# A change to a kernel

A Trainium2 kernel in raw Bass. Each change is traced through the code before it is run; then its result is given, and at the end why.

## The kernel

This version passes the check below. Parts that the changes do not touch are left out, as marked.

~~~python
from contextlib import ExitStack
import concourse.bass as bass
import numpy as np
from concourse import mybir
F32 = mybir.dt.float32
BF16 = mybir.dt.bfloat16
U8 = mybir.dt.uint8
I32 = mybir.dt.int32
U32 = mybir.dt.uint32
ALU = mybir.AluOpType
ACT = mybir.ActivationFunctionType
AX_X = mybir.AxisListType.X
T, D, G, DC = 64, 128, 6272, 96
P = 128
NC = G // P
KA = DC + 2
H0, DH0 = 4, 32
H1, DH1 = 16, 8
TOPK = 32
NEG = -1e30
FREQ = T + 1
RA = RB = 8
# ... lines 23 to 27 left out
NQ = H1 // SQ
GROUPS = [list(range(g, min(g + 4, NC))) for g in range(0, NC, 4)]
RING = 4
SLICE = 7
NSL = NC // SLICE
BANK = 512
SB0 = [(s, min(BANK, G - s)) for s in range(0, G, BANK)]
TWO_PI = 6.2831850
# ... lines 36 to 41 stand in the diff
BLOB_S = {"a_re": (P, D), "a_im": (P, D), "c_re": (P, D), "c_im": (P, D), "log_dt": (P, D),
          "turn0": (P, 1), "mask_h1": (P, H1)}
BLOB_M = {"film_w": (D, 4 * D), "wvT0": (D, DC), "g_in": (T, D), "b_in": (T, D), "g_out": (T, D), "b_out": (T, D),
          "gate": (P, 1), "sel_t": (P, T), "dft_x": (T, 2 * FREQ),
          "idft": (FREQ, 3 * T), "g_ffn": (D, 1), "b_ffn": (D, 1), "w1": (D, 4 * D), "b1T": (P, 4),
          "w2": (P, 4 * D), "eye_tri": (T, 2 * T), "gw1": (D, 32), "gb1": (32, 1), "gw2": (32, 32), "gb2": (32, 1),
          "u_w": (D, 32), "v_w": (D, 32), "conv": (D, 3), "out_w": (32, D), "iota8": (T, 8)}
BLOB_L = {"rgT": (D, 8), "moe_b1T": (P, 36),
          "wq1": (D, D), "wkT1": (D, KA), "wv1": (KA, D), "bq1": (D, 1), "scale1": (P, 1), "wo1": (P, NQ * D),
          "mask_q": (P, SQ), "sel_r": (P, P), "wk1": (KA, D), "rep_q": (P, KS), "wqT2": (D, D), "wkT2": (D, D), "wvT2": (D, D), "woT2": (D, D),
          "causal": (T, T), "mask_p": (P, 2), "wr": (D, 8), "norm_wT": (D, 8)}
BLOBS = {"blob_a": BLOB_A, "blob_s": BLOB_S, "blob_m": BLOB_M, "blob_l": BLOB_L}
ROWS = {0: {"film_b": 4 * D, "film_1": 4 * D, "out_b": D}, 32: {"moe_b2": 9 * D},
        64: {"e_mask": KA, "b2": D, "d_skip": D, "rb": 8, "bo1": D}}
ROWS_WIDTH = max(sum(t.values()) for t in ROWS.values())
def width(table):
    return sum(c for _, c in table.values())
def offsets(table):
    at, out = 0, {}
    for name, (r, c) in table.items():
        out[name] = (r, at, c)
        at += c
    return out
# ... lines 65 to 77 stand in the diff
q1_ps q1_bd qq1_ps qq1_bf ctx_bf v1_ps v1_sb
max_ps max_used negm1 fix_ps qq_fixed s1_ps p_ready pv_done acc_used z_part zt_ps o_ready y1_ps
qk2_ps q2_sb k2_bd v2_ps v2_bd s2_ps d2_ready p2_ready pT_ps pT_sb o2_ps o2_ready y2_ps
r6_ready h6_sb rt6_ps l6_max l6_exp e6_up_ps e6_gelu e6_gu e6_y_ps out_ready
# ... lines 82 to 85 left out
def perceiver_kernel(nc, dram, out):
    with ExitStack() as ctx:
        def sb(name, shape, dt=F32):
            return ctx.enter_context(nc.sbuf_tensor(name, shape, dt))
        S = {n: ctx.enter_context(nc.semaphore(n)) for n in SEMAPHORES}
        stack_ld = [ctx.enter_context(nc.semaphore(f"stack_ld{i}")) for i in range(2)]
        ld_ctxT = [ctx.enter_context(nc.semaphore(f"ld_ctxT{i}")) for i in range(4)]
        blob = {n: sb(n, [P, width(t)]) for n, t in BLOBS.items()}
        W = {}
        for bn, table in BLOBS.items():
            for n, (r, at, c) in offsets(table).items():
                W[n] = blob[bn][0:r, at:at + c]
# ... lines 98 to 103 left out
        onec = sb("onec", [P, 4 * T])
        one_at = {n: onec[part:part + 1, :] for part, table in ROWS.items() for n in table}
        ctxT = sb("ctxT", [P, G])
        ctxn = sb("ctxn", [P, NC * DC])
        scores = sb("scores", [P, 2 * G])
        late = sb("late", [P, G])
# ... lines 110 to 116 stand in the diff
                 late[:, 0:G // 2].bitcast(BF16)]
        kstack = [t[0:KS, a:a + G // 2].bitcast(BF16) for t, a in ((ctxn, 0), (moe_w1, 0), (ctxT, 0), (ctxT, G // 2))]
        e_gu = scores[:, G:G + 8 * 4 * P]
        e_dn = scores[:, G + 8 * 4 * P:G + 8 * 4 * P + 8 * 2 * D]
        gmask = ctxn[DC:DC + 1, 0:G // 4].bitcast(U8)
        tmask = sb("tmask", [P, 1], U8)
        st = sb("st", [T, 6]); mv = sb("mv", [T, 2]); ve = sb("ve", [T, 1]); rstd = sb("rstd", [T, 1])
        mhalf = sb("mhalf", [P, 1])
        x0 = sb("x0", [T, D]); xin = sb("xin", [T, D]); x0T = sb("x0T", [P, T])
        qq0 = sb("qq0", [KA, H0 * T])
        top = sb("top", [P, 2, TOPK])
# ... lines 128 to 134 stand in the diff
        xt2 = sb("xt2", [T, D]); nt = sb("nt", [T, D])
        nt2 = sb("nt2", [T, D]); x1 = sb("x1", [T, D]); uT = sb("uT", [P, T + 2])
        cumT = sb("cumT", [P, T]); g1 = sb("g1", [32, T]); ub = sb("ub", [32, T]); us = sb("us", [32, T])
        ge2 = sb("ge2", [32, T]); ge3 = sb("ge3", [32, T]); ge4 = sb("ge4", [32, T]); gpre = sb("gpre", [32, T]); rpre = sb("rpre", [T, 8])
# ... lines 139 to 144 left out
        mx = sb("mx", [P, 8, len(SB0)]); nm = sb("nm", [P, 8, 2])
        x4 = sb("x4", [T, D]); n4T = sb("n4T", [P, 2, T])
        q2 = sb("q2", [P, T]); m2 = sb("m2", [T, H1]); s2 = sb("s2", [T, H1])
        i2 = sb("i2", [T, H1]); ooT = sb("ooT", [P, T])
# ... lines 149 to 152 left out
        def carve(region, parts, *shapes):
            at, tiles = 0, []
            for shape in shapes:
                n = int(np.prod(shape))
                t = region[0:parts, at:at + n]
                if len(shape) > 1:
                    names = "abc"[:len(shape)]
                    t = t.rearrange(f"p ({' '.join(names)}) -> p {' '.join(names)}",
                                    **{k: v for k, v in zip(names, shape)})
                tiles.append(t)
                at += n
            assert at <= region.shape[1], (at, region.shape)
# ... lines 165 to 172 stand in the diff
        pre0, hid0, pab = carve(mid, P, (4 * T,), (4 * T,), (4 * D,))
        pa = pab[0:FREQ, 0:2 * D].rearrange("p (c d) -> p c d", c=2)
        pb = pab[0:FREQ, 2 * D:4 * D].rearrange("p (c d) -> p c d", c=2)
        y1 = xm
        pre, = carve(mid, P, (2, BANK))
        hid, krest = carve(probs, P, (9 * 4 * T,), (2, BANK))
        qbd, om = carve(ctxn[:, G // 2:], P, (H1, T), (2, SQ * T))
        qq1b_all, qst_all = carve(moe_w1[:, G // 2:], P, (H1 * T // 2,), (H1 * T // 2,))
        qrest, = carve(mid, P, (H1 * T,))
        qq1b, qst = qq1b_all[0:KA, :].bitcast(BF16), qst_all[0:KS, :].bitcast(BF16)
        o1, z1, zi, o2 = carve(mid, P, (NQ, T), (NQ, T), (NQ, T), (NQ, T))
# ... lines 184 to 195 stand in the diff
        @block.sync
# ... lines 197 to 210 stand in the diff
            sp.wait_ge(S["mask_row"], 4)
# ... lines 212 to 218 stand in the diff
            sp.dma_start(moe_w2, dram["moe_w2"]).then_inc(S["ld_w2"], 16)
            for m in range(H1 // 2):
                j = m // 2
                if m == 0:
                    sp.wait_ge(S["moe_y_ps"], 9)
                    sp.wait_ge(S["k_low"], len(SB0))
                elif m == 2:
                    sp.wait_ge(S["v1_ps"], len(SB0))
                    sp.wait_ge(S["ctx_bf"], 4)
                elif m % 2 == 0:
                    sp.wait_ge(S["s1_ps"], len(GROUPS) * (j - 1))
                slot = kstack[m % 4]
                if m < 4:
                    sp.dma_start(slot[48:64, :], dram["fill"][0:16, :].bitcast(BF16)).then_inc(stack_ld[j % 2], 16)
                    sp.dma_start(slot[SHIFT_ROW:SHIFT_ROW + 1, :], dram["fill"][16:17, :].bitcast(BF16)).then_inc(stack_ld[j % 2], 16)
                for row, kp, _ in STACK:
                    sp.dma_start(slot[row:row + PAIR, :], kpart[kp][PAIR * m:PAIR * (m + 1), :]).then_inc(stack_ld[j % 2], 16)
            sp.wait_ge(stack_ld[0], stack_count(2))
            sp.wait_ge(stack_ld[1], stack_count(3))
            sp.dma_start(e_gu, dram["e_gu"]).then_inc(S["ld_gu"], 16)
            sp.dma_start(e_dn, dram["e_dn"]).then_inc(S["ld_down"], 16)
            sp.wait_ge(S["out_ready"], 1)
            sp.dma_start(out, acc[:, 3, :]).then_inc(S["out_stored"], 16)
            sp.wait_ge(S["out_stored"], 16)
        @block.gpsimd
        def _(pool):
            chain = [0]
            def link(ins):
                chain[0] += 1
                ins.then_inc(S["pool_chain"], 1)
                pool.wait_ge(S["pool_chain"], chain[0])
            def rsqrt(n):
                pool.wait_ge(S["var_ready"], n)
# ... lines 252 to 271 stand in the diff
            tt(sar[:, :], sdt[:, :], W["a_re"], ALU.mult).then_inc(S["s4_theta"], 1)
            link(tt(sth[:, :], sdt[:, :], W["a_im"], ALU.mult))
            link(nc.gpsimd.tensor_scalar(stt_[:, :], sth[:, :], 1.0 / (2.0 * np.pi), 0.0, ALU.mult, ALU.add))
            for l in range(8):
                nc.gpsimd.tensor_scalar(turns[:, l, :], stt_[:, :], float(RB * l), 0.25, ALU.mult, ALU.add)
# ... lines 277 to 282 stand in the diff
            pool.wait_ge(S["s4_z"], 1)
            link(tt(g4[:, 4, :], smore[:, 0, :], smore[:, 1, :], ALU.mult))
            link(tt(g4[:, 5, :], smore[:, 0, :], smore[:, 2, :], ALU.mult))
            link(nc.gpsimd.tensor_scalar(g4[:, 6, :], g4[:, 4, :], 1.0, -1.0, ALU.mult, ALU.add))
            link(tt(g4[:, 7, :], g4[:, 6, :], W["a_re"], ALU.mult))
            link(tt(g4[:, 8, :], g4[:, 5, :], W["a_im"], ALU.mult))
            link(tt(g4[:, 9, :], g4[:, 7, :], g4[:, 8, :], ALU.add))
            link(tt(g4[:, 7, :], g4[:, 5, :], W["a_re"], ALU.mult))
            link(tt(g4[:, 8, :], g4[:, 6, :], W["a_im"], ALU.mult))
            link(tt(g4[:, 10, :], g4[:, 7, :], g4[:, 8, :], ALU.subtract))
            pool.wait_ge(S["s4_gain"], 1)
            link(tt(g4[:, 9, :], g4[:, 9, :], g4[:, 3, :], ALU.mult))
            link(tt(g4[:, 10, :], g4[:, 10, :], g4[:, 3, :], ALU.mult))
            link(tt(g4[:, 11, :], W["c_re"], g4[:, 9, :], ALU.mult))
            link(tt(g4[:, 12, :], W["c_im"], g4[:, 10, :], ALU.mult))
            link(tt(g4[:, 13, :], g4[:, 11, :], g4[:, 12, :], ALU.subtract))
            link(tt(g4[:, 11, :], W["c_re"], g4[:, 10, :], ALU.mult))
            link(tt(g4[:, 12, :], W["c_im"], g4[:, 9, :], ALU.mult))
            link(tt(g4[:, 14, :], g4[:, 11, :], g4[:, 12, :], ALU.add))
            nc.gpsimd.tensor_scalar(g4[0:64, 0, :], g4[0:64, 13, :], 2.0, 0.0, ALU.mult, ALU.add)
            nc.gpsimd.tensor_scalar(g4[64:128, 0, :], g4[64:128, 14, :], -2.0, 0.0, ALU.mult, ALU.add)
            nc.gpsimd.tensor_scalar(g4[0:64, 1, :], g4[0:64, 14, :], -2.0, 0.0, ALU.mult, ALU.add)
            link(nc.gpsimd.tensor_scalar(g4[64:128, 1, :], g4[64:128, 13, :], -2.0, 0.0, ALU.mult, ALU.add))
            pool.wait_ge(S["s4_sin"], 1)
            pool.wait_ge(S["s4_mag"], 1)
            al = g4[:, 0:1, :].to_broadcast([P, 8, D])
            be = g4[:, 1:2, :].to_broadcast([P, 8, D])
# ... lines 310 to 312 left out
            tt(s4p[:, :, :].rearrange("p d l -> p l d"), kint[:, 16:24, :], mags[:, 0:8, :], ALU.mult).then_inc(S["s4_pq"], 1)
            tt(s4q[:, :, :].rearrange("p d l -> p l d"), turns[:, 16:24, :], mags[:, 8:16, :], ALU.mult).then_inc(S["s4_pq"], 1)
            pool.wait_ge(S["ld_m"], 16)
# ... lines 316 to 321 stand in the diff
                a, b = ctx_cuts[i], ctx_cuts[i + 1]
                pool.wait_ge(ld_ctxT[i], 16)
                nc.gpsimd.tensor_scalar(ctx_bf[:, a:b], ctxT[0:KA, a:b], 1.0, 0.0, ALU.mult, ALU.add).then_inc(S["ctx_bf"], 1)
            def key_low(n):
                s, w = SB0[n]
                pool.wait_ge(S["k_mid"], n + 1)
                tt(kpart[2][:, s:s + w], krest[:, n % 2, 0:w], kpart[1][:, s:s + w], ALU.subtract).then_inc(S["k_low"], 1)
            done = 0
            for norm, keys in K_LOW:
                for n in range(done, keys):
                    key_low(n)
                if norm:
                    rsqrt(norm)
                done = keys
            for n in range(7, 11):
                rsqrt(n)
        @block.scalar
        def _(act):
            chain = [0]
            def link(ins):
                chain[0] += 1
                ins.then_inc(S["act_chain"], 1)
                act.wait_ge(S["act_chain"], chain[0])
# ... lines 345 to 350 stand in the diff
                last = A_(mags[:, 8 + l, :], sar[:, :], ACT.Exp, scale=float(l))
            link(A_(smore[:, 0, :], sar[:, :], ACT.Exp))
            last.then_inc(S["s4_mag"], 1)
            def evac_scores(n):
# ... lines 355 to 366 stand in the diff
                A_(ztop[:, k, :], top[:, k, :], ACT.Exp, bias=negm0[:, k:k + 1], accum_out=z0[:, k:k + 1])\
# ... lines 368 to 378 stand in the diff
                    if s >= 2:
                        act.wait_ge(S["slice_used"], s - 1)
                    slot = (s % 2) * 2 + k
# ... lines 382 to 391 stand in the diff
                s, w = SB0[n]
                act.wait_ge(S["k_ps"], n + 1)
                A_(kpart[0][:, s:s + w], A[:, n % 4, 0:w], ACT.Copy).then_inc(S["k_hi"], 1)
            def key_mid(n):
                s, w = SB0[n]
                act.wait_ge(S["k_rest"], n + 1)
                A_(kpart[1][:, s:s + w], krest[:, n % 2, 0:w], ACT.Copy).then_inc(S["k_mid"], 1)
# ... lines 399 to 406 left out
            A_(hid0[:, :], pre0[:, :], ACT.Gelu).then_inc(S["gelu0_ready"], 1)
# ... lines 408 to 410 left out
            A_(ge2[:, :], gpre[:, :], ACT.Exp, scale=-1.0).then_inc(S["g2_exp"], 1)
            keys_at("gla")
            act.wait_ge(S["route_pre"], 1)
            A_(rex[:, :], rpre[:, :], ACT.Exp, scale=-1.0).then_inc(S["route_exp"], 1)
            keys_at("moe")
            key_mid(len(SB0) - 1)
            for p in range(5):
                act.wait_ge(S["moe_pre"], p + 1)
                w = BANK if p < 4 else 256
                A_(hid[:, p * BANK:p * BANK + w], pre[:, p % 2, 0:w], ACT.Gelu).then_inc(S["moe_gelu"], 1)
            for b in range(V_GAP):
                act.wait_ge(S["v1_ps"], b + 1)
                A_(v1[:, 4 * b * D:(4 * b + 4) * D], B[b % 2][:, :], ACT.Copy).then_inc(S["v1_sb"], 1)
            act.wait_ge(S["qst_ps"], 1)
            A_(qst[:, :], A[0:KS, 2:4, :].rearrange("p a b -> p (a b)"), ACT.Copy).then_inc(S["qst_hi"], 1)
            act.wait_ge(S["qst_rest"], 1)
            A_(qst[64:KS, :], qrest[64:KS, :], ACT.Copy).then_inc(S["qst_mid"], 1)
            for b in range(V_GAP, 13):
                act.wait_ge(S["v1_ps"], b + 1)
                n = min(4, NC - 4 * b)
                A_(v1[:, 4 * b * D:(4 * b + n) * D], B[b % 2][:, 0:n * D], ACT.Copy).then_inc(S["v1_sb"], 1)
# ... lines 432 to 443 left out
            A_(p2[:, :, :], d2[:, :, :], ACT.Exp).then_inc(S["p2_ready"], 1)
            act.wait_ge(S["l6_max"], 1)
            A_(ex6[:, :], B[3][0:T, 0:8], ACT.Exp, bias=nm6[:, :], accum_out=z6[:, :]).then_inc(S["l6_exp"], 1)
            for p in range(4):
                act.wait_ge(S["e6_up_ps"], p + 1)
                src = A[:, p, :].rearrange("p (e u f t) -> p e u f t", e=2, u=2, f=2)[:, :, 0, :, :]
                A_(gl6[:, 2 * p:2 * p + 2, :, :], src, ACT.Gelu).then_inc(S["e6_gelu"], 1)
        @block.vector
        def _(dve):
# ... lines 453 to 455 left out
            def link(ins):
                chain[0] += 1
                ins.then_inc(S["vec_chain"], 1)
                dve.wait_ge(S["vec_chain"], chain[0])
            def layernorm(dst, src, signal=None, meanwhile=None):
                link(V.bn_stats(st[:, :], src))
                link(V.bn_aggr(mv[:, :], st[:, :]))
                V.tensor_scalar_add(ve[:, :], mv[:, 1:2], EPS_LN).then_inc(S["var_ready"], 1)
# ... lines 464 to 466 left out
                dve.wait_ge(S["rstd_ready"], norm[0])
# ... lines 468 to 481 left out
            V.tensor_tensor(q0bd[:, :].rearrange("p (h t) -> p h t", h=H0),
                            B[0][:, T:2 * T].unsqueeze(1).to_broadcast([P, H0, T]),
                            W["mask_h0"].unsqueeze(2).to_broadcast([P, H0, T]), ALU.mult).then_inc(S["q0_bd"], 1)
            dve.wait_ge(S["qq0_ps"], 1)
            V.tensor_copy(qq0[:, :], B[1][0:KA, 0:H0 * T]).then_inc(S["qq0_sb"], 1)
            layernorm(xin[:, :], x0[:, :])
            def chunk_max(n):
                k, (s, w) = n // len(SB0), SB0[n % len(SB0)]
                dve.wait_ge(S["scores_evac"], n + 1)
                for i in range(w // P):
                    c = s // P + i
                    last = V.max(cand[:, k, 8 * c:8 * c + 8], scores[:, k * G + c * P:k * G + (c + 1) * P])
                last.then_inc(S["scores_max"], 1)
            def top32(k):
                dve.wait_ge(S["scores_max"], len(SB0) * (k + 1))
                for r in range(TOPK // 8):
                    src = cand if r == 0 else cwork
                    link(V.max(top[:, k, 8 * r:8 * r + 8], src[:, k, :]))
                    if r < TOPK // 8 - 1:
                        link(V.match_replace(cwork[:, k, :], top[:, k, 8 * r:8 * r + 8], src[:, k, :], -3e38))
                tau = top[:, k, TOPK - 1:TOPK]
                V.tensor_scalar(negm0[:, k:k + 1], top[:, k, 0:1], -1.0, None, ALU.mult).then_inc(S["cand_ready"], 1)
                link(V.tensor_scalar(ge[:, :], cand[:, k, :], tau, None, ALU.is_ge))
                link(V.tensor_reduce(cnt[:, 2 * k:2 * k + 1], ge[:, :], AX_X, ALU.add))
                link(V.tensor_reduce(cnt[:, 2 * k + 1:2 * k + 2],
                                     ge[:, :].rearrange("p (c e) -> p c e", e=8)[:, :, 7], AX_X, ALU.add))
# ... lines 508 to 514 stand in the diff
                    link(V.tensor_scalar(g4[:, 14, :], stt_[:, :], 1.0, 0.25, ALU.mult, ALU.add))
                    link(V.tensor_scalar(g4[:, 13, :], g4[:, 14, :], ROUND, ROUND, ALU.add, ALU.subtract))
                    link(V.tensor_scalar(g4[:, 12, :], stt_[:, :], ROUND, ROUND, ALU.add, ALU.subtract))
                    link(V.tensor_tensor(smore[:, 3, :], g4[:, 14, :], g4[:, 13, :], ALU.subtract))
                    V.tensor_tensor(smore[:, 4, :], stt_[:, :], g4[:, 12, :], ALU.subtract).then_inc(S["s4_cs"], 1)
                    dve.wait_ge(S["s4_inv"], 1)
                    V.reciprocal(g4[:, 3, :], g4[:, 2, :]).then_inc(S["s4_gain"], 1)
            top32(0)
# ... lines 523 to 538 stand in the diff
            need_exact = dve.value_load(flag[0:1, 0:1], min_val=0, max_val=1)
            with dve.If(need_exact > 0):
                step = [0]
                def slow(ins):
# ... lines 543 to 548 stand in the diff
                        src = tile if r == 0 else late[:, :]
                        slow(V.max(top[:, k, 8 * r:8 * r + 8], src))
                        slow(V.match_replace(late[:, :], top[:, k, 8 * r:8 * r + 8], src, -3e38))
                    slow(V.tensor_scalar(late[:, :], late[:, :], -2e38, -1e36, ALU.is_gt, ALU.mult))
                    slow(V.tensor_tensor(tile, tile, late[:, :], ALU.add))
            V.tensor_scalar(negm0[:, :], top[:, :, 0], -1.0, None, ALU.mult).then_inc(S["topk_final"], 1)
            dve.wait_ge(S["topk_final"], 1)
            V.tensor_scalar(rz0[:, :], top[:, :, 0], -1.0, None, ALU.mult).then_inc(S["negm0"], 2)
            dve.wait_ge(S["ld_tmask"], 16)
# ... lines 558 to 574 stand in the diff
                    dve.wait_ge(S["ld_rows"], 16 * len(ROWS))
                    V.scalar_tensor_tensor(W["film_1"], W["film_b"], W["gate"][0:1, :], W["film_1"],
                                           ALU.mult, ALU.add).then_inc(S["film_row"], 1)
                    link(V.tensor_tensor(xin[:, :], xin[:, :], W["g_in"], ALU.mult))
                    link(V.tensor_tensor(xin[:, :], xin[:, :], W["b_in"], ALU.add))
            def key_rest(place):
                for n in range(*K_AT[place]):
                    s, w = SB0[n]
                    dve.wait_ge(S["k_hi"], n + 1)
                    if n >= 2:
# ... lines 585 to 592 stand in the diff
            link(V.tensor_tensor(sh[:, :], x0[:, :], B[1][0:T, 3 * D:4 * D], ALU.add))
            key_rest("film")
            dve.wait_ge(S["xf_ps"], 1)
            xf = B[2][0:FREQ, 0:2 * D].rearrange("p (c d) -> p c d", c=2)
            dve.wait_ge(S["kf_sb"], 1)
            V.tensor_tensor(pa[:, :, :], xf, kf[:, 0:1, :].to_broadcast([FREQ, 2, D]), ALU.mult)
            V.tensor_tensor(pb[:, :, :], xf, kf[:, 1:2, :].to_broadcast([FREQ, 2, D]), ALU.mult).then_inc(S["prod_ready"], 1)
            key_rest("xf")
            dve.wait_ge(S["y_ps"], 1)
# ... lines 602 to 608 left out
            dve.wait_ge(S["up0_ps"], 1)
            V.tensor_tensor(pre0[:, :].rearrange("p (c t) -> p c t", c=4), B[3][:, 0:4 * T].rearrange("p (c t) -> p c t", c=4),
                            W["b1T"].unsqueeze(2).to_broadcast([P, 4, T]), ALU.add).then_inc(S["pre0_ready"], 1)
# ... lines 612 to 688 left out
            V.tensor_tensor(qbd[:, :, :], q1[:, :].unsqueeze(1).to_broadcast([P, H1, T]),
                            W["mask_h1"].unsqueeze(2).to_broadcast([P, H1, T]), ALU.mult).then_inc(S["q1_bd"], 1)
            dve.wait_ge(S["qq1_ps"], 2)
            V.tensor_copy(qq1b[:, :], A[0:KA, 0:2, :].rearrange("p a b -> p (a b)")).then_inc(S["qq1_bf"], 1)
# ... lines 693 to 700 left out
            def shift_quad(j):
                dve.wait_ge(S["max_used"], 2 * len(SB0) * (j + 1))
# ... lines 703 to 716 left out
            for j in range(NQ):
# ... lines 718 to 721 left out
                dve.wait_ge(S["pv_done"], len(GROUPS) * (j + 1))
                for i in range(2):
                    V.tensor_tensor(om[:, i, :].rearrange("p (h t) -> p h t", h=SQ),
                                    B[i][:, 0:SQ * T].rearrange("p (h t) -> p h t", h=SQ),
                                    W["mask_q"].unsqueeze(2).to_broadcast([P, SQ, T]), ALU.mult).then_inc(S["acc_used"], 1)
# ... lines 727 to 741 left out
            V.tensor_tensor(kbd[:, :, :], B[3][:, T:2 * T].unsqueeze(1).to_broadcast([P, H1, T]),
                            W["mask_h1"].unsqueeze(2).to_broadcast([P, H1, T]), ALU.mult).then_inc(S["k2_bd"], 1)
            dve.wait_ge(S["v2_ps"], 1)
            V.tensor_tensor(vbd[:, :, :, :], B[0][:, 0:D].rearrange("p (q h c) -> p q h c", h=2, c=8),
                            W["mask_p"].unsqueeze(1).unsqueeze(3).to_broadcast([P, 8, 2, 8]), ALU.mult).then_inc(S["v2_bd"], 1)
# ... lines 747 to 755 left out
            V.tensor_copy(pT[:, :, :], A[:, 2, :].rearrange("p (q t) -> p q t", q=8)).then_inc(S["pT_sb"], 1)
            dve.wait_ge(S["o2_ps"], 1)
            V.tensor_tensor(oo[:, :].rearrange("p (h c) -> p h c", c=8), B[1][0:T, 0:D].rearrange("p (h c) -> p h c", c=8),
                            i2[:, :].unsqueeze(2).to_broadcast([T, H1, 8]), ALU.mult).then_inc(S["o2_ready"], 1)
# ... lines 760 to 767 left out
            V.scalar_tensor_tensor(ve[:, :], msq[:, 0:1], EPS_RMS, mv[:, 1:2], ALU.add, ALU.add).then_inc(S["var_ready"], 1)
            V.tensor_scalar_add(nt[:, :], u6[:, :], 0.0).then_inc(S["norm_ready"], 1)
            norm[0] += 1
            dve.wait_ge(S["rstd_ready"], norm[0])
# ... lines 772 to 776 left out
            V.tensor_tensor(h6e[:, :, :], h6T[:, :].unsqueeze(1).to_broadcast([P, 8, T]),
                            W["norm_wT"].unsqueeze(2).to_broadcast([P, 8, T]), ALU.mult).then_inc(S["h6_sb"], 1)
# ... lines 779 to 809 left out
        def _(pe):
            mm = nc.tensor.matmul
            idT = W["ident"][0:T, 0:T]
            def one(out_, lhsT, rhs, start=True, stop=True):
                return mm(out_, lhsT, rhs, start=start, stop=stop)
# ... lines 815 to 821 left out
            one(B[1][0:KA, 0:H0 * T], W["wkT0"], q0bd[:, :], stop=False)
            one(B[1][0:KA, 0:H0 * T], W["e_mask"], one_at["e_mask"], start=False).then_inc(S["qq0_ps"], 1)
            pe.wait_ge(S["qq0_sb"], 1)
            for n in range(2 * len(SB0)):
# ... lines 826 to 832 stand in the diff
                one(A[:, n % 4, 0:w], qq0[:, k * P:(k + 1) * P], ctxT[0:KA, s:s + w]).then_inc(S["scores_ps"], 1)
# ... lines 834 to 890 stand in the diff
                    if n >= 4:
                        pe.wait_ge(S["k_rest"], n - 3)
                    one(A[:, n % 4, 0:w], W["wk1"], ctxT[0:KA, s:s + w]).then_inc(S["k_ps"], 1)
            pe.wait_ge(S["kf_sb"], 1)
            pe.wait_ge(S["film_row"], 1)
            pe.wait_ge(S["flag_ps"], 1)
            pe.wait_ge(S["topk_final"], 1)
            one(B[1][0:T, :], one_at["film_b"][:, 0:T], W["film_1"], stop=False)
            pe.wait_ge(S["cT_sb"], 1)
            pe.wait_ge(S["wcf_sb"], 1)
            one(B[1][0:T, :], cT[:, :], wcf[:, :], start=False).then_inc(S["film_ps"], 1)
            pe.wait_ge(S["ld_l"], 16)
            project_keys("film")
            pe.wait_ge(S["xm_ready"], 1)
            for c in range(2):
                last = one(B[2][0:FREQ, c * D:(c + 1) * D], W["dft_x"][:, c * FREQ:(c + 1) * FREQ], xm2[:, :])
            last.then_inc(S["xf_ps"], 1)
            project_keys("xf")
            pe.wait_ge(S["prod_ready"], 1)
# ... lines 910 to 913 left out
            one(yo, W["idft"][:, 2 * T:], pa[:, 1, :], start=False).then_inc(S["y_ps"], 1)
# ... lines 915 to 920 left out
            last.then_inc(S["up0_ps"], 1)
# ... lines 922 to 951 left out
            one(B[3][0:T, 0:8], one_at["rb"][:, 0:T], W["rb"], start=False).then_inc(S["route_ps"], 1)
# ... lines 953 to 969 left out
            pe.wait_ge(S["k_rest"], len(SB0))
# ... lines 971 to 993 left out
            for i in range(2):
                one(A[0:KA, i, :], W["wkT1"], qbd[:, 8 * i:8 * i + 8, :].rearrange("p h t -> p (h t)")).then_inc(S["qq1_ps"], 1)
# ... lines 996 to 1132 left out
    for row, _, _ in STACK:
# ... lines 1134 to 1141 left out
def lay_out(i):
# ... lines 1143 to 1147 left out
    x0, a0, m0, x1, a1, m1 = ({k[len(s):]: v for k, v in i.items() if k.startswith(s)} for s in
# ... lines 1149 to 1171 left out
    w["wk1"] = np.concatenate([x1["Wk"], np.zeros((1, D), np.float32), x1["bk"][None]], 0)
    w["wv1"] = np.concatenate([x1["Wv"], np.zeros((1, D), np.float32), x1["bv"][None]], 0)
    w["scale1"] = over(x1["scale"], P).reshape(P, 1)
    w["wo1"] = np.concatenate([np.tile(x1["Wo"][32 * j:32 * j + 32], (4, 1)) for j in range(NQ)], 1)
# ... lines 1176 to 1178 left out
    w["wr"], w["norm_wT"] = m1["Wr"], m1["norm_w"].T
    out = {}
    for bn, table in BLOBS.items():
        a = np.zeros((P, width(table)), np.float32)
# ... lines 1183 to 1185 left out
    out["rows"] = np.zeros((3, ROWS_WIDTH), np.float32)
    for part, table in ROWS.items():
        at = 0
        for n, k in table.items():
            out["rows"][part // 32, at:at + k] = w[n]
            at += k
# ... lines 1192 to 1198 stand in the diff
    out["moe_w1"] = np.concatenate([m0["w1"].transpose(1, 0, 2).reshape(D, -1), m0["sw1"]], 1)
    out["moe_w2"] = np.concatenate([m0["w2"].reshape(32, P, D), m0["sw2"].reshape(4, P, D)], 0).transpose(1, 0, 2).reshape(P, -1)
    out["e_gu"] = np.concatenate([m1["Wg"], m1["Wu"]], 2).transpose(1, 0, 2).reshape(D, -1)
    out["e_dn"] = m1["Wd"].reshape(16, P, D).transpose(1, 0, 2).reshape(P, -1)
    return {k: np.ascontiguousarray(a) for k, a in out.items()}
def kernel(**inputs):
# ... lines 1205 to 1208 left out
    dram = {n: nc.dram_tensor(f"in_{n}", a.shape, mybir.dt.from_np(a.dtype), kind="ExternalInput").ap()
            for n, a in arrays.items()}
    out = nc.dram_tensor("out", (T, D), F32, kind="ExternalOutput").ap()
    perceiver_kernel(nc, dram, out)
    r = _run(nc, [{f"in_{n}": a for n, a in arrays.items()}], core_ids=[0])
    return r.results[0]["out"].reshape(1, T, D)
~~~

## The check

Each version is built for the chip and then run in the instruction-level simulator with its race detector on. The run must end, and the outputs must be finite and agree with the reference within bounds. A version can fail by a data race, a semaphore race, a deadlock, NaN or inf, wrong values, a read of memory that it has not written, or a refusal by the build. The simulator fills memory that was never written with NaN and refuses most reads of bytes that still belong to an earlier tile. The race detector takes semaphore waits and drains, with what follows from them, as order. Queue order serves between TensorE's matmuls and transposes, except in the row-tile case below; on another engine it does not order a compute instruction's write after an earlier compute instruction's read, whatever the distance. It also counts as data races, when nothing orders them, two engines on one PSUM bank and 32-partition quadrant, reads included; two matmuls from different row tiles of one tiling mode into one bank and quadrant; and two Pool instructions in which different Q7 cores both read or both write the same 16 partitions, the cores being counted from each operand's start partition. A wait on an engine's compute instruction covers its earlier compute instructions. Most reads of SBUF or PSUM bytes last written under another tensor's name are refused, padding included.

## Change 1, to the kernel above

~~~diff
--- before.py
+++ after.py
@@ -36,6 +36,8 @@
 ROUND = 1.5 * 2.0 ** 23
 K_AT = {"film": (0, 1), "xf": (1, 2), "y": (2, 4), "up": (4, 5), "mlp": (5, 8), "gla": (8, 10), "moe": (10, 13)}
 K_LOW = [(3, 2), (4, 4), (5, 4), (6, 9), (None, 13)]
+KF_AT = 4
+SIN_AT, TURNS_AT = 13, 7
 V_GAP = 5
 EPS_LN, EPS_RMS = 1e-5, 1e-6
 BLOB_A = {"x": (T, D), "ident": (P, P), "wq0": (D, D), "wkT0": (D, KA), "mask_h0": (P, H0)}
@@ -65,13 +67,13 @@
 SEMAPHORES = """
 tokT_ps tokT_sb norm_ready k_ps k_hi k_rest k_mid k_low qst_ps qst_hi qst_rest qst_mid qst_sb
 ld_a ld_s ld_m ld_l ld_rows ld_gmask ld_tmask ld_ctx ld_dft ld_w1 ld_w2 ld_gu ld_down out_stored
-var_ready rstd_ready ctx_aug mask_row
+var_ready rstd_ready mask_row
 q0_ps q0_bd qq0_ps qq0_sb
 scores_ps scores_evac scores_max cand_ready negm0 z0_ready sel0_ready
 rep_ready flag_ps topk_final e_ready w_ready slice_used attnT_ps attnT_sb
 dt_ready s4_theta s4_turns s4_sin s4_mag s4_pq m1_ps m1_sb kf_ps kf_sb
 s4_z s4_cs s4_inv s4_gain
-wcf_ps wcf_sb film_row cT_ps cT_sb film_ps xm_ready xf_ps prod_ready y_ps up0_ps
+wcf_ps wcf_sb film_row c2T_ps c2T_sb c2_ps c2_sb cT_ps cT_sb film_ps xm_ready xf_ps prod_ready y_ps up0_ps
 pre0_ready gelu0_ready mlp0_ps
 ut_ps ut_sb g1_ps g1_sb g2_ps g2_pre g2_exp glob_ready diag_ready blk1_ps
 route_ps route_pre route_exp moe_up_ps moe_pre moe_gelu moe_y_ps moe_acc
@@ -110,7 +112,6 @@
         probs = sb("probs", [P, RING * 1024])
         moe_w1 = sb("moe_w1", [P, 9 * 4 * D])
         moe_w2 = ctxn[:, 0:9 * 4 * D]
-        attnT = late[:, 0:NC * T]
         ctx_bf = late[0:KA, NC * T:NC * T + G // 2].bitcast(BF16)
         v1 = scores[:, 0:NC * D]
         kpart = [scores[:, G:G + G // 2].bitcast(BF16), scores[:, G + G // 2:2 * G].bitcast(BF16),
@@ -128,7 +129,8 @@
         cnt = sb("cnt", [P, 4]); bad = sb("bad", [P, 2]); flag = sb("flag", [1, 2], I32)
         flagf = sb("flagf", [1, 4])
         negm0 = sb("negm0", [P, 2]); ztop = sb("ztop", [P, 2, TOPK]); z0 = sb("z0", [P, 2]); rz0 = sb("rz0", [P, 2])
-        tmf = sb("tmf", [P, 1]); seln = sb("seln", [P, 2, T])
+        tmf = sb("tmf", [P, 1]); seln = sb("seln", [P, T]); rho = sb("rho", [P, 1])
+        c2T = sb("c2T", [DC, P]); c2 = sb("c2", [P, DC])
         cT = sb("cT", [DC, T]); wcf = probs[0:DC, RING * 1024 - 4 * D:RING * 1024];
         xm = sb("xm", [T, D]); xm2 = sb("xm2", [T, D]); kf = sb("kf", [FREQ, 2, D])
         sh = sb("sh", [T, D]); xt = sb("xt", [T, D]); hn = sb("hn", [T, D]); hT = sb("hT", [P, T])
@@ -165,8 +167,9 @@
             return tiles
         mid = sb("mid", [P, 2 * 2 * NC * 8])
         cand, cwork = carve(mid, P, (2, NC * 8), (2, NC * 8))
-        m1, dft_k = carve(late, P, (8, D), (RB * 2 * FREQ,))
-        s4p, s4q, g4, ge = carve(moe_w1, P, (D, RA), (D, RB), (16, D), (NC * 8,))
+        s4p, s4q, g4, _, ge = carve(moe_w1, P, (D, RA), (D, RB), (16, D), (16,), (NC * 8,))
+        m1, dft_k = carve(moe_w1[:, D * (RA + RB):], P, (8, D), (RB * 2 * FREQ,))
+        attnT, = carve(mid, P, (3, BANK))
         turns, kint = carve(late, P, (24, D), (24, D))
         mags, smore = carve(probs, P, (16, D), (5, D))
         sdt, sar, sth, stt_, q0bd = carve(scores[:, 2 * G - 6 * D:2 * G], P, (D,), (D,), (D,), (D,), (H0 * T,))
@@ -184,12 +187,13 @@
         kbd, d2_all, p2_all, pT = carve(probs, P, (H1, T), (H1, T), (H1, T), (8, T))
         d2, p2 = d2_all[0:T], p2_all[0:T]
         vbd, = carve(mid[:, 4 * NQ * T:], P, (8, 2, 8))
-        h6e, gl6, gu6 = carve(attnT, P, (8, T), (8, 2, T), (8, 2, T))
+        h6e, gl6, gu6 = carve(late, P, (8, T), (8, 2, T), (8, 2, T))
         u1 = v = n3 = n4 = hn
         h6, oo = nt2, nt2
         A = ctx.enter_context(nc.psum_tensor("A", [P, 4, BANK], F32))
         B = [ctx.enter_context(nc.psum_tensor(f"B{i}", [P, BANK], F32)) for i in range(4)]
         block = ctx.enter_context(nc.Block())
+        attn_bank = [B[2], B[3], A[:, 0, :], A[:, 1, :]]
         def chunk_cols(t, c):
             return t[:, c * P:(c + 1) * P]
         ctx_cuts = [0, 3 * BANK, 6 * BANK, 9 * BANK, G]
@@ -197,14 +201,13 @@
         def _(sp):
             sp.dma_start(blob["blob_a"][:, :], dram["blob_a"]).then_inc(S["ld_a"], 16)
             sp.dma_start(gmask, dram["gmask"]).then_inc(S["ld_gmask"], 16)
+            sp.dma_start(blob["blob_s"][:, :], dram["blob_s"]).then_inc(S["ld_s"], 16)
             for part, table in ROWS.items():
                 n = sum(table.values())
                 sp.dma_start(rows[part:part + 1, 0:n], dram["rows"][part // 32:part // 32 + 1, 0:n]).then_inc(S["ld_rows"], 16)
             for i in range(4):
                 a, b = ctx_cuts[i], ctx_cuts[i + 1]
-                sp.dma_start(ctxT[0:DC, a:b], dram["ctxT"][:, a:b]).then_inc(ld_ctxT[i], 16)
-                if i == 0:
-                    sp.dma_start(blob["blob_s"][:, :], dram["blob_s"]).then_inc(S["ld_s"], 16)
+                sp.dma_start(ctxT[0:KA, a:b], dram["ctxT"][:, a:b]).then_inc(ld_ctxT[i], 16)
             sp.dma_start(tmask[:, :], dram["tmask"]).then_inc(S["ld_tmask"], 16)
             sp.dma_start(blob["blob_m"][:, :], dram["blob_m"]).then_inc(S["ld_m"], 16)
             sp.dma_start(blob["blob_l"][:, :], dram["blob_l"]).then_inc(S["ld_l"], 16)
@@ -212,7 +215,7 @@
             sp.dma_start(ctxn[:, :], dram["ctxn"]).then_inc(S["ld_ctx"], 16)
             sp.wait_ge(S["s4_pq"], 2)
             sp.dma_start(dft_k, dram["dft_k"]).then_inc(S["ld_dft"], 16)
-            sp.wait_ge(S["m1_ps"], 1)
+            sp.wait_ge(S["kf_ps"], 1)
             sp.wait_ge(S["rep_ready"], 1)
             sp.dma_start(moe_w1[:, :], dram["moe_w1"]).then_inc(S["ld_w1"], 16)
             sp.wait_ge(S["cT_ps"], 1)
@@ -252,20 +255,7 @@
                 nc.gpsimd.tensor_tensor(rstd[:, :], ve[:, :], mhalf[0:T, :], ALU.pow).then_inc(S["rstd_ready"], 1)
                 pool.wait_ge(S["rstd_ready"], n)
             link(nc.gpsimd.memset(mhalf[:, :], -0.5))
-            for i in range(4):
-                a, b = ctx_cuts[i], ctx_cuts[i + 1]
-                nc.gpsimd.memset(ctxT[DC:KA, a:b], 1.0).then_inc(S["ctx_aug"], 1)
-            pool.wait_ge(S["ctx_aug"], 4)
             rsqrt(1)
-            pool.wait_ge(S["ld_gmask"], 16)
-            for i in range(4):
-                a, b = ctx_cuts[i], ctx_cuts[i + 1]
-                pool.wait_ge(S["ctx_aug"], i + 1)
-                nc.gpsimd.tensor_scalar(ctxT[DC:DC + 1, a:b], gmask[:, a:b], -1.0, -NEG, ALU.add, ALU.mult)\
-                    .then_inc(S["mask_row"], 1)
-                pool.wait_ge(S["mask_row"], i + 1)
-                if i == 0:
-                    rsqrt(2)
             tt = nc.gpsimd.tensor_tensor
             pool.wait_ge(S["dt_ready"], 1)
             pool.wait_ge(S["ld_s"], 16)
@@ -277,6 +267,7 @@
                 nc.gpsimd.tensor_scalar(turns[:, 8 + l, :], stt_[:, :], float(RB * l), 0.0, ALU.mult, ALU.add)
                 last = nc.gpsimd.tensor_scalar(turns[:, 16 + l, :], stt_[:, :], float(l), W["turn0"], ALU.mult, ALU.add)
             last.then_inc(S["s4_turns"], 1)
+            rsqrt(2)
             link(tt(g4[:, 0, :], W["a_re"], W["a_re"], ALU.mult))
             link(tt(g4[:, 1, :], W["a_im"], W["a_im"], ALU.mult))
             tt(g4[:, 2, :], g4[:, 0, :], g4[:, 1, :], ALU.add).then_inc(S["s4_inv"], 1)
@@ -316,6 +307,7 @@
             for j in range(3):
                 nc.gpsimd.tensor_scalar(diag[:, j, :], W["ident"], W["conv"][:, j:j + 1], 0.0, ALU.mult, ALU.add)\
                     .then_inc(S["diag_ready"], 1)
+            pool.wait_ge(S["s4_pq"], 2)
             pool.wait_ge(S["topk_final"], 1)
             pool.wait_ge(S["mask_row"], 4)
             for i in range(4):
@@ -345,6 +337,11 @@
             A_ = nc.scalar.activation
             act.wait_ge(S["ld_s"], 16)
             A_(sdt[:, :], W["log_dt"], ACT.Exp).then_inc(S["dt_ready"], 1)
+            act.wait_ge(S["ld_gmask"], 16)
+            for i in range(4):
+                a, b = ctx_cuts[i], ctx_cuts[i + 1]
+                act.wait_ge(ld_ctxT[i], 16)
+                A_(ctxT[DC:DC + 1, a:b], gmask[:, a:b], ACT.Copy, scale=-NEG, bias=NEG).then_inc(S["mask_row"], 1)
             act.wait_ge(S["s4_theta"], 1)
             for l in range(8):
                 A_(mags[:, l, :], sar[:, :], ACT.Exp, scale=float(RB * l))
@@ -355,12 +352,12 @@
                 k, (s, w) = n // len(SB0), SB0[n % len(SB0)]
                 act.wait_ge(S["scores_ps"], n + 1)
                 A_(scores[:, k * G + s:k * G + s + w], A[:, n % 4, 0:w], ACT.Copy).then_inc(S["scores_evac"], 1)
-            for n in range(4):
+            for n in range(SIN_AT):
                 evac_scores(n)
             act.wait_ge(S["s4_cs"], 1)
             A_(turns[:, :, :], kint[:, :, :], ACT.Sin, scale=TWO_PI).then_inc(S["s4_sin"], 1)
             A_(smore[:, 1:3, :], smore[:, 3:5, :], ACT.Sin, scale=TWO_PI).then_inc(S["s4_z"], 1)
-            for n in range(4, 2 * len(SB0)):
+            for n in range(SIN_AT, 2 * len(SB0)):
                 evac_scores(n)
             for k in range(2):
                 act.wait_ge(S["negm0"], k + 1)
@@ -368,11 +365,10 @@
                     .then_inc(S["z0_ready"], 1)
             act.wait_ge(S["s4_pq"], 2)
             act.wait_ge(S["topk_final"], 1)
-            banks = [list(range(b, min(b + 8, NC))) for b in range(0, NC, 8)]
             def evac_attn(b):
                 act.wait_ge(S["attnT_ps"], b + 1)
-                a, n = banks[b][0], len(banks[b])
-                A_(attnT[:, a * T:(a + n) * T], B[2 + b % 2][:, 0:n * T], ACT.Copy).then_inc(S["attnT_sb"], 1)
+                n = len(GROUPS[b]) * P
+                A_(attnT[:, b % 3, 0:n], attn_bank[b % 4][:, 0:n], ACT.Copy).then_inc(S["attnT_sb"], 1)
             done = 0
             for s in range(NSL):
                 for k in range(2):
@@ -382,10 +378,10 @@
                     A_(probs[:, slot * 896:(slot + 1) * 896],
                        scores[:, k * G + s * 896:k * G + (s + 1) * 896], ACT.Exp, bias=negm0[:, k:k + 1])\
                         .then_inc(S["e_ready"], 1)
-                while s >= 1 and done < len(banks) and banks[done][-1] < SLICE * (s - 1):
+                while s >= 1 and GROUPS[done][-1] < SLICE * (s - 1):
                     evac_attn(done)
                     done += 1
-            while done < len(banks):
+            while done < len(GROUPS):
                 evac_attn(done)
                 done += 1
             def key_hi(n):
@@ -508,7 +504,7 @@
                 link(V.tensor_tensor(bad[:, k:k + 1], cnt[:, 2 * k:2 * k + 1], cnt[:, 2 * k + 1:2 * k + 2], ALU.add))
             for n in range(len(SB0)):
                 chunk_max(n)
-                if n == 1:
+                if n == TURNS_AT - 1:
                     dve.wait_ge(S["s4_turns"], 1)
                     link(V.tensor_scalar(kint, turns, ROUND, ROUND, ALU.add, ALU.subtract))
                     link(V.tensor_tensor(kint, turns, kint, ALU.subtract))
@@ -523,16 +519,8 @@
             for n in range(len(SB0), 2 * len(SB0)):
                 chunk_max(n)
             top32(1)
-            dve.wait_ge(S["m1_ps"], 1)
-            for q in range(2):
-                V.tensor_tensor(m1[:, 4 * q:4 * q + 4, :].rearrange("p g (d b) -> p (g d) b", b=RB),
-                                A[:, q, :].rearrange("p (g d b) -> p (g d) b", g=4, b=RB),
-                                W["mask_h1"].unsqueeze(1).unsqueeze(3).to_broadcast([P, 4, H1, RB])
-                                .rearrange("p g d b -> p g d b"), ALU.mult).then_inc(S["m1_sb"], 1)
             dve.wait_ge(S["scores_evac"], 2 * len(SB0))
             V.tensor_scalar_add(rz0[:, :], bad[:, :], 0.0).then_inc(S["rep_ready"], 1)
-            dve.wait_ge(S["kf_ps"], 1)
-            V.tensor_copy(kf[:, :, :], A[0:FREQ, 3, 0:2 * D].rearrange("p (c d) -> p c d", c=2)).then_inc(S["kf_sb"], 1)
             dve.wait_ge(S["flag_ps"], 1)
             link(V.tensor_reduce(flagf[:, 0:1], B[1][0:1, 0:2], AX_X, ALU.add))
             link(V.tensor_scalar(flag[:, 0:1], flagf[:, 0:1], float(2 * P * TOPK), None, ALU.is_gt))
@@ -543,6 +531,7 @@
                     step[0] += 1
                     ins.then_inc(S["vec_slow"], 1)
                     dve.wait_ge(S["vec_slow"], step[0])
+                dve.wait_ge(S["s4_pq"], 2)
                 for k in range(2):
                     tile = scores[:, k * G:(k + 1) * G]
                     for r in range(TOPK // 8):
@@ -558,17 +547,29 @@
             link(V.tensor_copy(tmf[:, :], tmask[:, :]))
             dve.wait_ge(S["z0_ready"], 2)
             link(V.reciprocal(rz0[:, :], z0[:, :]))
+            link(V.tensor_tensor(rho[:, :], z0[:, 1:2], rz0[:, 0:1], ALU.mult))
             link(V.tensor_scalar(rz0[:, :], rz0[:, :], tmf[:, :], 1.0 / H0, ALU.mult, ALU.mult))
             dve.wait_ge(S["ld_m"], 16)
-            for k in range(2):
-                V.tensor_scalar(seln[:, k, :], W["sel_t"], rz0[:, k:k + 1], None, ALU.mult).then_inc(S["sel0_ready"], 1)
+            V.tensor_scalar(seln[:, :], W["sel_t"], rz0[:, 1:2], None, ALU.mult).then_inc(S["sel0_ready"], 1)
             for s in range(NSL):
+                e = [probs[:, ((s % 2) * 2 + k) * 896:((s % 2) * 2 + k + 1) * 896] for k in range(2)]
                 for k in range(2):
                     dve.wait_ge(S["e_ready"], 2 * s + k + 1)
-                    slot = (s % 2) * 2 + k
-                    e = probs[:, slot * 896:(slot + 1) * 896]
-                    V.scalar_tensor_tensor(e, scores[:, k * G + s * 896:k * G + (s + 1) * 896],
-                                           top[:, k, TOPK - 1:TOPK], e, ALU.is_ge, ALU.mult).then_inc(S["w_ready"], 1)
+                    last = V.scalar_tensor_tensor(e[k], scores[:, k * G + s * 896:k * G + (s + 1) * 896],
+                                                  top[:, k, TOPK - 1:TOPK], e[k], ALU.is_ge, ALU.mult)
+                link(last)
+                V.scalar_tensor_tensor(e[0], e[0], rho[:, :], e[1], ALU.mult, ALU.add).then_inc(S["w_ready"], 1)
+                if s == 0:
+                    dve.wait_ge(S["m1_ps"], 1)
+                    for q in range(2):
+                        V.tensor_tensor(m1[:, 4 * q:4 * q + 4, :].rearrange("p g (d b) -> p (g d) b", b=RB),
+                                        A[:, q, :].rearrange("p (g d b) -> p (g d) b", g=4, b=RB),
+                                        W["mask_h1"].unsqueeze(1).unsqueeze(3).to_broadcast([P, 4, H1, RB])
+                                        .rearrange("p g d b -> p g d b"), ALU.mult).then_inc(S["m1_sb"], 1)
+                if s == KF_AT:
+                    dve.wait_ge(S["kf_ps"], 1)
+                    V.tensor_copy(kf[:, :, :], A[0:FREQ, 3, 0:2 * D].rearrange("p (c d) -> p c d", c=2))\
+                        .then_inc(S["kf_sb"], 1)
                 if s == 2:
                     dve.wait_ge(S["wcf_ps"], 1)
                     V.tensor_scalar(wcf[:, :], A[0:DC, 2, :], W["gate"][0:DC, :], None, ALU.mult).then_inc(S["wcf_sb"], 1)
@@ -585,8 +586,12 @@
                         dve.wait_ge(S["k_low"], n - 1)
                     V.tensor_tensor(krest[:, n % 2, 0:w], A[:, n % 4, 0:w], kpart[0][:, s:s + w], ALU.subtract)\
                         .then_inc(S["k_rest"], 1)
+            dve.wait_ge(S["c2T_ps"], 1)
+            V.tensor_copy(c2T[:, :], B[0][0:DC, 0:P]).then_inc(S["c2T_sb"], 1)
+            dve.wait_ge(S["c2_ps"], 1)
+            V.tensor_copy(c2[:, :], B[1][:, 0:DC]).then_inc(S["c2_sb"], 1)
             dve.wait_ge(S["cT_ps"], 1)
-            V.tensor_copy(cT[:, :], B[0][0:DC, 0:T]).then_inc(S["cT_sb"], 1)
+            V.tensor_copy(cT[:, :], B[0][0:DC, P:P + T]).then_inc(S["cT_sb"], 1)
             dve.wait_ge(S["film_ps"], 1)
             link(V.tensor_tensor(xm[:, :], xin[:, :], B[1][0:T, 0:D], ALU.mult))
             V.tensor_tensor(xm2[:, :], xm[:, :], B[1][0:T, D:2 * D], ALU.add).then_inc(S["xm_ready"], 1)
@@ -826,7 +831,6 @@
                 k, (s, w) = n // len(SB0), SB0[n % len(SB0)]
                 if k == 0 and s in ctx_cuts:
                     pe.wait_ge(ld_ctxT[ctx_cuts.index(s)], 16)
-                    pe.wait_ge(S["ctx_aug"], ctx_cuts.index(s) + 1)
                     pe.wait_ge(S["mask_row"], ctx_cuts.index(s) + 1)
                 if n >= 4:
                     pe.wait_ge(S["scores_evac"], n - 3)
@@ -834,57 +838,63 @@
             pe.wait_ge(S["ld_m"], 16)
             pe.wait_ge(S["scores_evac"], 2 * len(SB0))
             one(A[0:DC, 2, :], W["wvT0"], W["film_w"]).then_inc(S["wcf_ps"], 1)
+            pe.wait_ge(S["rep_ready"], 1)
+            one(B[1][0:1, 0:2], onec[:, 0:1], bad[:, :]).then_inc(S["flag_ps"], 1)
             pe.wait_ge(S["s4_pq"], 2)
             for g in range(8):
                 last = one(A[:, g // 4, (g % 4) * P:(g % 4 + 1) * P],
                            s4p[:, 16 * g:16 * g + 16, :].rearrange("p d l -> p (d l)"),
                            s4q[:, 16 * g:16 * g + 16, :].rearrange("p d l -> p (d l)"))
             last.then_inc(S["m1_ps"], 1)
-            pe.wait_ge(S["ld_dft"], 16)
-            pe.wait_ge(S["m1_sb"], 2)
-            for ri_ in range(2):
-                o = A[0:FREQ, 3, ri_ * D:(ri_ + 1) * D]
-                for bb in range(RB):
-                    last = one(o, dft_k[:, (bb * 2 + ri_) * FREQ:(bb * 2 + ri_ + 1) * FREQ],
-                               m1[:, :, :].rearrange("p g (d b) -> p b (g d)", b=RB)[:, bb, :],
-                               start=(bb == 0), stop=(bb == RB - 1 and ri_ == 1))
-                if ri_ == 0:
-                    last = one(o, one_at["d_skip"][:, 0:FREQ], W["d_skip"], start=False)
-            last.then_inc(S["kf_ps"], 1)
-            pe.wait_ge(S["rep_ready"], 1)
-            one(B[1][0:1, 0:2], onec[:, 0:1], bad[:, :]).then_inc(S["flag_ps"], 1)
-            pe.wait_ge(S["sel0_ready"], 2)
+            def spectrum():
+                pe.wait_ge(S["ld_dft"], 16)
+                pe.wait_ge(S["m1_sb"], 2)
+                for ri_ in range(2):
+                    o = A[0:FREQ, 3, ri_ * D:(ri_ + 1) * D]
+                    for bb in range(RB):
+                        last = one(o, dft_k[:, (bb * 2 + ri_) * FREQ:(bb * 2 + ri_ + 1) * FREQ],
+                                   m1[:, :, :].rearrange("p g (d b) -> p b (g d)", b=RB)[:, bb, :],
+                                   start=(bb == 0), stop=(bb == RB - 1 and ri_ == 1))
+                    if ri_ == 0:
+                        last = one(o, one_at["d_skip"][:, 0:FREQ], W["d_skip"], start=False)
+                last.then_inc(S["kf_ps"], 1)
             pe.wait_ge(S["ld_ctx"], 16)
-            banks = [list(range(b, min(b + 8, NC))) for b in range(0, NC, 8)]
             def values(b):
                 pe.wait_ge(S["attnT_sb"], b + 1)
-                for c in banks[b]:
-                    last = one(B[0][0:DC, 0:T], ctxn[:, c * DC:(c + 1) * DC], attnT[:, c * T:(c + 1) * T],
+                for i, c in enumerate(GROUPS[b]):
+                    last = one(B[0][0:DC, 0:P], ctxn[:, c * DC:(c + 1) * DC], attnT[:, b % 3, i * P:(i + 1) * P],
                                start=(c == 0), stop=(c == NC - 1))
-                if b == len(banks) - 1:
-                    last.then_inc(S["cT_ps"], 1)
-            for c in range(NC):
-                s, i = divmod(c, SLICE)
-                if i == 0:
-                    pe.wait_ge(S["w_ready"], 2 * s + 2)
-                b = c // 8
-                if c % 8 == 0 and b >= 2:
-                    pe.wait_ge(S["attnT_sb"], b - 1)
-                for k in range(2):
-                    slot = (s % 2) * 2 + k
-                    last = one(B[2 + b % 2][:, (c % 8) * T:(c % 8 + 1) * T],
-                               probs[:, slot * 896 + i * P:slot * 896 + (i + 1) * P], seln[:, k, :],
-                               start=(k == 0), stop=(k == 1))
-                if c in (banks[b][-1],) and i == SLICE - 1:
-                    last.then_inc(S["attnT_ps"], 1)
-                    pe.nop().then_inc(S["slice_used"], 1)
-                elif c == banks[b][-1]:
-                    last.then_inc(S["attnT_ps"], 1)
-                elif i == SLICE - 1:
-                    last.then_inc(S["slice_used"], 1)
-                if c == banks[b][-1] and b >= 1:
-                    values(b - 1)
-            values(len(banks) - 1)
+                if b == len(GROUPS) - 1:
+                    last.then_inc(S["c2T_ps"], 1)
+            for b, cs in enumerate(GROUPS):
+                if b == 2:
+                    pe.wait_ge(S["m1_sb"], 2)
+                if b >= 4:
+                    pe.wait_ge(S["attnT_sb"], b - 3)
+                for i, c in enumerate(cs):
+                    s = c // SLICE
+                    if c % SLICE == 0:
+                        pe.wait_ge(S["w_ready"], s + 1)
+                    last = nc.tensor.transpose(attn_bank[b % 4][:, i * P:(i + 1) * P],
+                                               probs[:, (s % 2) * 2 * 896 + (c % SLICE) * P:(s % 2) * 2 * 896 + (c % SLICE + 1) * P],
+                                               W["ident"])
+                    if c == cs[-1]:
+                        last.then_inc(S["attnT_ps"], 1)
+                    if c % SLICE == SLICE - 1:
+                        (pe.nop() if c == cs[-1] else last).then_inc(S["slice_used"], 1)
+                if b >= 2:
+                    values(b - 2)
+                if b == 3:
+                    spectrum()
+            values(len(GROUPS) - 2)
+            values(len(GROUPS) - 1)
+            pe.wait_ge(S["flag_ps"], 1)
+            pe.wait_ge(S["topk_final"], 1)
+            pe.wait_ge(S["c2T_sb"], 1)
+            nc.tensor.transpose(B[1][:, 0:DC], c2T[:, :], W["ident"][0:DC, 0:DC]).then_inc(S["c2_ps"], 1)
+            pe.wait_ge(S["c2_sb"], 1)
+            pe.wait_ge(S["sel0_ready"], 1)
+            one(B[0][0:DC, P:P + T], c2[:, :], seln[:, :]).then_inc(S["cT_ps"], 1)
             def project_keys(place):
                 for n in range(*K_AT[place]):
                     s, w = SB0[n]
@@ -1192,7 +1202,7 @@
     out["dft_k"] = w["dft_k"]
     out["fill"] = np.concatenate([np.zeros((16, G // 2), np.uint32), np.full((1, G // 2), 0x3F803F80, np.uint32)], 0).view(np.float32)
     c = i["ctx_768"][0]
-    out["ctxT"] = c.T
+    out["ctxT"] = np.concatenate([c.T, np.zeros((1, G), np.float32), np.ones((1, G), np.float32)], 0)
     out["ctxn"] = c.reshape(NC, P, DC).transpose(1, 0, 2).reshape(P, -1)
     out["gmask"] = i["mask_BxS2_bf1"].view(np.uint8).reshape(1, G)
     out["tmask"] = dup(i["mask_BxS_bf1"].view(np.uint8).reshape(T, 1))
~~~

### Trace

1. Hunks in order.
 - Constants `KF_AT`, `SIN_AT`, `TURNS_AT`. Semaphore `ctx_aug` goes; `c2T_ps/sb` and `c2_ps/sb` come.
 - `attnT` moves from `late` to `mid` as (3, 512). `seln` shrinks to [P, T]. `rho`, `c2T`, `c2` are new.
 - `m1` and `dft_k` move from `late` to `moe_w1`, with a 16-word gap before `ge`. `h6e, gl6, gu6` are carved from `late`. `attn_bank` = B2, B3, A0, A1.
 - SP: `blob_s` is loaded earlier, `ctxT` loads 98 rows, and `moe_w1` waits on `kf_ps`.
 - Pool: memsets and mask row removed, `rsqrt(2)` later, an `s4_pq` wait before `ctx_bf`.
 - ACT: writes the mask row; Sin after 13 evacuations; attention evacuated by `GROUPS`.
 - DVE: turns at n == 6; m1 and kf copies inside the slice loop; an `s4_pq` wait in the exact branch; a combine with `rho`; copies of c2T and c2.
 - PE: flag earlier, fp32 transposes, `spectrum()` at b == 3, c2T → c2 → cT. Host: `ctxT` gains rows of zeros and ones.

2. Mask row. The DMA writes `ctxT[0:KA, a:b]`; ACT waits `ld_ctxT[i]` and `ld_gmask`, then writes row 96 with `scale=-NEG, bias=NEG`: mask 1 gives 0, mask 0 gives -1e30, as before. Row 97 holds ones from the host. The start partition 96 is legal. PE waits both `ld_ctxT` and `mask_row`. `gmask` lies in `ctxn`, whose load waits `mask_row` 4. This closes.

3. Does moving `rsqrt(2)` block anything? After `rsqrt(1)` Pool needs `dt_ready` and `ld_s`, then gives `s4_theta` and `s4_turns`; no other printed wait on DVE precedes it. DVE sits in its second layernorm until then and reaches `chunk_max(6)` afterwards, by which time `s4_turns` is set. ACT evacuates 0..12 before `s4_cs`; DVE needs only `scores_evac` 7. Then `s4_z` and `s4_gain` flow to Pool. No cycle.
 `sdt`..`stt_` lie in the last 768 columns of `scores`, first rewritten at evacuation n = 24 or later. ACT has waited `s4_cs` by then, and `s4_cs` follows the reads of `stt_`. ACT's own `sar` reads end at `link(A_(smore[:, 0, :]...))`. This closes too.

4. `moe_w1` columns: s4p 0..1024, s4q ..2048, g4 2048..4096, gap ..4112, ge 4112..4504 of 4608. m1 covers 2048..3072. dft_k has 8·2·65 = 1040 columns, 3072..4112, ending exactly at `ge`.
 g4 is last read by Pool before `s4_pq`; the dft DMA waits `s4_pq` 2, and m1 is written after `m1_ps`, whose matmuls wait `s4_pq`. The `moe_w1` load waits `kf_ps` (dft_k, m1 read) and `rep_ready` (ge finished). No overlap in time.

5. `late`: turns and kint (0..6144) are read by Pool up to `s4_pq`. The exact branch waits `s4_pq` before writing `late`, and `ctx_bf` (3136..6272) waits it also. kpart[2] follows on Pool. The old `m1_ps` wait used to give this order; the new waits replace it.

6. `mid`: attnT takes 1536 of 1568 words over `cand`/`cwork`. ACT waits `topk_final`, later than `top32(1)`. The later `pab` and `pre0` writes follow `c2T_ps` on DVE, after all reads of attnT. Closed.

7. Arithmetic. e0·(z1/z0)+e1, then `seln` scaled by `rz0[:, 1:2]` (mask/(4·z1)), gives e0/z0+e1/z1. `link(last)` orders both masked products before the in-place combine; `rho` is linked before `rz0` is rewritten. The transpose gives [g, p]; `ctxn.T @ attnT` gives c2T [96, 128]; its transpose gives c2 [128, 96]; `c2.T @ seln` gives cT [96, 64]. Shapes and dtypes fit, and each group fits one bank.

8. PSUM. A0/A1 first hold m1; b == 2 waits `m1_sb` 2. For b ≥ 4, `attnT_sb` b-3 frees bank b-4. The c2T group in B0 is uninterrupted, since spectrum is in A3 and flag in B1. A2 is read by DVE for wcf while PE works in other banks. cT goes into B0 after `c2T_sb`; c2 goes into B1 after `topk_final`, later than the flag read; film into B1 after `c2_sb`. `project_keys` reuses A only after `values(12)` waited on every evacuation, and `kf_sb` precedes A3's next use unless n = 3 runs early; that is in "y", after film's `kf_sb` wait.

9. attnT slots. ACT rewrites slot b%3 after `attnT_ps` b+1. That transpose is issued after `values(b-3)`, which ran in trip b-1, and matmuls complete in program order. `values(b-2)` waits `attnT_sb` b-1. Both directions hold.

10. Deadlock, by trips.
 - ACT s = 2 needs `slice_used` 1 (c = 6, trip 1), then evacuates group 0. Trip 2's `values(0)` passes.
 - c = 13 in trip 3 gives `slice_used` 2 before c = 14 asks for `w_ready` 3. s = 3 evacuates groups 1 and 2, so `values(1)` passes and spectrum runs. DVE asks for `kf_ps` only after giving `w_ready` 5.
 - s = 4 needs c = 20, and evacuates 3 and 4. s = 5 needs c = 27, trip 6, whose `values(4)` needs count 5, present. It evacuates 5 and 6.
 - s = 6 needs c = 34 and evacuates group 7 (31 < 35). The final loop does 8..12; trip 10 needs `attnT_sb` 7 and then 9. No stop.

11. Probs reuse. s+2 on ACT waits `slice_used` s+1. Is each increment a completion? c%7 == 6 falls at 6, 13, 20, 27, 34, 41, 48; group ends are 3, 7, ..., 27, ..., 47, 48. They coincide at 27 and 48, where `pe.nop()` carries the count. The 48 count is never awaited (largest awaited is 5), but 27 gives `slice_used` 4, which ACT awaits at s = 5 before overwriting slots 2 and 3, including the slot 2 that transposes 21..27 read.
 The Trainium skill's PSUM page says an increment on a trailing nop is not a completion signal. On silicon this is a real gap: the other waits ACT has made by then reach only `attnT_ps` 5, that is c = 19. The check states that a wait on an engine's compute instruction covers its earlier compute instructions, and that queue order serves between TensorE's matmuls and transposes. If the nop counts as such an instruction, the transposes are covered. In time, ACT must still dispatch, and `attnT_ps` of the same transposes was issued one instruction before. The old code had the nop only at 48, so its passing gives no evidence.

12. Space: c2T, c2 and rho add 900 bytes and seln gives back 256; small, and the total cannot be formed from the printed lines.

13. Everything but step 11 closes on a printed wait. The riskiest access is ACT's exp into slot 2 at s = 5, ordered by `(pe.nop() if c == cs[-1] else last).then_inc(S["slice_used"], 1)` only under the check's covering rule. By that rule a pass is forecast; a data race on `probs` is the alternative.

Verdict before the run: it passes the check (chance of passing: 64 in 100).

### Result

The version failed with a data race.

~~~text
RaceCondition: Single-core race (core 0)
WRITE(probs) without proper synchronization with prior op READ(probs) which is PE instruction #91, but this WRITE is only synchronized with PE instructions through #90.
Prior Instruction I-1798 :  PE Matmult wait:S[w_ready]>=4 out=[dt.float32@B3_set+128:[[512, 128], [1, 128]]] in=[dt.float32@blob_a_set+128:[[486, 128], [1, 128]], dt.float32@probs_set+1792:[[4096, 128], [1, 128]]] start_tensor_calc=True stop_tensor_calc=True is_transpose=True tile_size=(128, 128) tile_position=(0, 0) 
Current Instruction I-425 : ACT Activation wait:S[slice_used]>=4 out=[dt.float32@probs_set+1792:[[4096, 128], [1, 896]]] in=[dt.float32@scores_set+4480:[[12544, 128], [1, 896]], dt.float32@negm0_set:[[2, 128], [1, 1]], 1, 0] func=ActivationFunctionType.Exp  update:S[e_ready]++1
~~~

## Trying a fix

Step 11 found it: ACT's exp at s = 5 writes `probs` column 1792 after `slice_used` 4, which the nop at c = 27 gives. The detector credits PE only through #90; transpose #91, reading column 1792, stays uncovered. Completion can come from that transpose's own `attnT_ps` 7.

~~~diff
--- before.py
+++ after.py
@@ -374,5 +374,9 @@
                 for k in range(2):
                     if s >= 2:
-                        act.wait_ge(S["slice_used"], s - 1)
+                        end = SLICE * (s - 1)
+                        if end % 4 == 0:
+                            act.wait_ge(S["attnT_ps"], end // 4)
+                        else:
+                            act.wait_ge(S["slice_used"], s - 1 - end // (4 * SLICE))
                     slot = (s % 2) * 2 + k
                     A_(probs[:, slot * 896:(slot + 1) * 896],
@@ -881,6 +885,6 @@
                     if c == cs[-1]:
                         last.then_inc(S["attnT_ps"], 1)
-                    if c % SLICE == SLICE - 1:
-                        (pe.nop() if c == cs[-1] else last).then_inc(S["slice_used"], 1)
+                    elif c % SLICE == SLICE - 1:
+                        last.then_inc(S["slice_used"], 1)
                 if b >= 2:
                     values(b - 2)
~~~

At s = 5 ACT waits `attnT_ps` 7, carried by transpose 27 itself; at s = 6 it waits `slice_used` 4, now carried by c = 34. Earlier counts stay 1, 2, 3, and the unawaited nop at 48 also goes. Trip 6 needs only `w_ready` 4 and attention copies made by s = 4, so no cycle arises. Count slips look unlikely; a second fault in the moved buffers or the left-out lines is the main risk. Chance of passing: 77 in 100.

The patched version passed the check.

The run confirms that the wait on `attnT_ps` 7 closes the reported race and that the new counts build and end; the patched version was not run on a chip. It cures the fault: that increment sits on the transpose of c = 27, the last one reading slot 2 in slice 3, so no order beyond the need is added and no part of the change is given up. The text of the try gave `attnT_ps` 7 to the wrong transpose: #91, which reads column 1792 and writes B3 from column 128, is c = 21, and `attnT_ps` 7 is carried by c = 27. The wait covers #91 all the same, because transposes on the TensorEngine complete in program order. Dropping the nop at c = 48 was not tested alone, but nothing awaits that count.

## Why change 1 failed

The rule that decides is the Trainium skill's on its PSUM page: the sequencer lets a nop go once earlier instructions are dispatched, so its increment can land while matmuls are in flight. Before the change the groups of eight ended together with a slice only at c = 48, the seventh increment, and ACT awaits at most five. A chip could overwrite slot 2 while a transpose reads it.

The trace in hindsight. Step 11 went wrong at its close. It found the nop at c = 27, the wait at s = 5 and slot 2, and cited the rule, then excused it with "If the nop counts as such an instruction, the transposes are covered". A nop is a sequencer instruction on the page it cited, so the check's "A wait on an engine's compute instruction covers its earlier compute instructions" does not reach through it.

Its other comfort fails too: `attnT_ps` 7 sits on the c = 27 transpose, but in the failing version ACT awaits it only in the evacuations after the s = 5 exps, so it orders nothing there. The patched version moves such a wait ahead of them. "ACT must still dispatch" is timing, not order.

A number was also off: the earlier waits reach c = 20 through `slice_used` 3, not c = 19. Step 3 has a slip as well: `sdt` starts at column 5504 of the k = 1 half, which evacuation n = 23 (5120 to 5631) already rewrites, not n = 24; that is still after the `s4_cs` wait, so its conclusion holds. The remark that the old nop came only at c = 48 is right. Step 13 inherited the error.

To carry over. When regrouping a loop moves where two increments coincide, recompute which increments land on a PE nop and whether any wait needs them. With no covering wait or drain on PE before it, a nop's increment shows dispatch, not completion of the matmuls before it.
